# Final output tile of the feed-forward tail split into two column halves across GELU, down projection, residual add and scatter

A Trainium2 kernel in raw Bass, reviewed for correctness before it was run.

## The reference

~~~python
import numpy as np
import jax
import jax.numpy as jnp
def _softmax(x, axis=-1):
    return jax.nn.softmax(x, axis=axis)
def _gelu(x):
    return jax.nn.gelu(x, approximate=True)
def _silu(x):
    return jax.nn.silu(x)
def _sigmoid(x):
    return jax.nn.sigmoid(x)
def _layernorm(x, axis=-1, eps=1e-05):
    m = jnp.mean(x, axis=axis, keepdims=True)
    v = jnp.var(x, axis=axis, keepdims=True)
    return (x - m) / jnp.sqrt(v + eps)
def _scatter_add(tgt, idx, src, axis=0):
    return tgt.at[idx].add(src)
def _segment_sum(src, seg, n):
    return jax.ops.segment_sum(src, seg, n)
kernel_name = 'mk_flamingo_gated_d1_seqx_r8_39692e'
def setup_inputs(seed: int=0):
    np.random.seed(seed)
    _w = jnp.asarray
    def _rec_inputs():
        import jax
        import jax.numpy as jnp
        _rk = jax.random.key(seed)
        x = -0.0003929 + 0.9999 * jax.random.normal(jax.random.fold_in(_rk, 1), (32, 64, 512), jnp.float32)
        _lenS = 64 - jax.random.randint(jax.random.fold_in(_rk, 7), (32,), 0, max(1, 64 // 4) + 1, jnp.int32)
        _lenS2 = 64 - jax.random.randint(jax.random.fold_in(_rk, 8), (32,), 0, max(1, 64 // 4) + 1, jnp.int32)
        _ctx_1024P = jax.random.normal(jax.random.fold_in(_rk, 11), (32, 16, 128), jnp.float32)
        _ctx_1024c = jax.random.dirichlet(jax.random.fold_in(_rk, 511), 0.3 * jnp.ones((16,), jnp.float32), (32, 64))
        _ctx_1024t = jnp.einsum('bsk,bkd->bsd', _ctx_1024c, _ctx_1024P)
        _ctx_1024t = _ctx_1024t * jax.lax.rsqrt(jnp.mean(jnp.square(_ctx_1024t)) + 1e-12) * 0.953939
        ctx_1024 = -1.39393e-06 + 0.999914 * (_ctx_1024t + 0.3 * jax.random.normal(jax.random.fold_in(_rk, 611), (32, 64, 128), jnp.float32))
        _g = jax.random.normal(jax.random.fold_in(_rk, 9001), (2, 1), jnp.float32)
        _g = jnp.sign(_g) * jnp.maximum(jnp.abs(_g), 1.0) + (_g == 0) * 1.0
        g_xattn = _g[0]
        g_ffn = _g[1]
        return (x, ctx_1024, g_xattn, g_ffn)
    x, ctx_1024, g_xattn, g_ffn = _rec_inputs()
    def _L0_xattn_setup():
        import jax, jax.numpy as jnp
        import numpy as np
        import math
        DIM_V = 64
        key = jax.random.key(seed)
        k1, k2, k3, k4, k5, k6 = jax.random.split(key, 6)
        B, C, N, M = (8, DIM_V, 512, 128)
        pcd_up = jax.random.normal(k1, (B, C, N), dtype=jnp.float32)
        pcd_down = jax.random.normal(k2, (B, C, M), dtype=jnp.float32)
        s = 1.0 / math.sqrt(C)
        Wq = jax.random.normal(k3, (C, C), dtype=jnp.float32) * s
        Wk = jax.random.normal(k4, (C, C), dtype=jnp.float32) * s
        Wv = jax.random.normal(k5, (C, C), dtype=jnp.float32) * s
        Wskip = jax.random.normal(k6, (C, C), dtype=jnp.float32) * s
        return {'pcd_up': pcd_up, 'pcd_down': pcd_down, 'Wq': Wq, 'Wk': Wk, 'Wv': Wv, 'Wskip': Wskip}
    _L0_xattn_all = _L0_xattn_setup()
    _L0_xattn_in = {k: v for k, v in _L0_xattn_all.items() if k in ('Wq', 'Wk', 'Wv', 'Wskip')}
    del _L0_xattn_all
    def _L0_ffn_setup():
        import jax, jax.numpy as jnp
        import numpy as np
        B, L, H, Dh, M = (4, 256, 16, 32, 128)
        D = H * Dh
        key = jax.random.key(seed)
        kx, ku, kd, kp = jax.random.split(key, 4)
        x = jax.random.normal(kx, (B, L, D), dtype=jnp.float32)
        up = jax.random.normal(ku, (H, Dh, M), dtype=jnp.float32)
        down = jax.random.normal(kd, (H, M, Dh), dtype=jnp.float32)
        perm = jax.random.permutation(kp, D)
        return {'x': x, 'up': up, 'down': down, 'perm': perm}
    _L0_ffn_all = _L0_ffn_setup()
    _L0_ffn_in = {k: v for k, v in _L0_ffn_all.items() if k in ('up', 'down', 'perm')}
    del _L0_ffn_all
    return {'x': x, 'ctx_1024': ctx_1024, 'g_xattn': g_xattn, 'g_ffn': g_ffn, 'L0_xattn_Wq': _L0_xattn_in['Wq'], 'L0_xattn_Wk': _L0_xattn_in['Wk'], 'L0_xattn_Wv': _L0_xattn_in['Wv'], 'L0_xattn_Wskip': _L0_xattn_in['Wskip'], 'L0_ffn_up': _L0_ffn_in['up'], 'L0_ffn_down': _L0_ffn_in['down'], 'L0_ffn_perm': _L0_ffn_in['perm']}
def reference(x, ctx_1024, g_xattn, g_ffn, L0_xattn_Wq, L0_xattn_Wk, L0_xattn_Wv, L0_xattn_Wskip, L0_ffn_up, L0_ffn_down, L0_ffn_perm):
    import jax
    import jax.numpy as jnp
    def _L0_xattn_ref(pcd_up, pcd_down, Wq, Wk, Wv, Wskip):
        import jax, jax.numpy as jnp
        import numpy as np
        import math
        DIM_V = 64
        q = jnp.einsum('oc,bcn->bon', Wq, pcd_up)
        k = jnp.einsum('oc,bcm->bom', Wk, pcd_down)
        v = jnp.einsum('oc,bcm->bom', Wv, pcd_down)
        C = q.shape[1]
        scale = jnp.sqrt(jnp.asarray(C, dtype=q.dtype))
        energy = jnp.einsum('bcn,bcm->bnm', q, k) / scale
        attention = jax.nn.softmax(energy, axis=-1)
        x = jnp.einsum('bnm,bcm->bcn', attention, v)
        skip = jnp.einsum('oc,bcn->bon', Wskip, pcd_up)
        return skip + x
    def _L0_ffn_ref(x, up, down, perm):
        import jax, jax.numpy as jnp
        import numpy as np
        B, L, H, Dh, M = (4, 256, 16, 32, 128)
        D = H * Dh
        b, l, Dm = x.shape
        h, d = (up.shape[0], up.shape[1])
        unperm = jnp.argsort(perm)
        t = x.reshape(b * l, Dm)
        t = t[:, perm]
        t = t.reshape(b * l, h, d)
        t = jnp.einsum('bhd,hdm->bhm', t, up)
        t = jax.nn.gelu(t, approximate=False)
        t = jnp.einsum('bhm,hmd->bhd', t, down)
        t = t.reshape(b * l, h * d)
        t = t[:, unperm]
        out = t.reshape(b, l, Dm)
        return out
    x = x + jnp.tanh(g_xattn[0]) * _L0_xattn_ref(_layernorm(x, axis=-1), ctx_1024, L0_xattn_Wq, L0_xattn_Wk, L0_xattn_Wv, L0_xattn_Wskip)
    x = x + jnp.tanh(g_ffn[0]) * _L0_ffn_ref(_layernorm(x, axis=-1), L0_ffn_up, L0_ffn_down, L0_ffn_perm)
    return x
_drawn_inputs = setup_inputs
def setup_inputs(seed=0):
    import zlib
    import numpy as np
    out = dict(_drawn_inputs(seed))
    spreads = {}
    factors = {}
    for name, (base, spread) in spreads.items():
        noise = np.random.default_rng([zlib.crc32(name.encode()), seed]).standard_normal(out[name].shape)
        drawn = base * np.exp(spread * noise) if base else spread * noise
        out[name] = jnp.asarray(drawn.astype(out[name].dtype))
    for name, factor in factors.items():
        out[name] = (out[name] * factor).astype(out[name].dtype)
    return out
~~~

## The kernel before

This version passed the check below.

~~~python
from contextlib import ExitStack
import concourse.bass as bass
from concourse import mybir
from concourse.alu_op_type import AluOpType as ALU
ACT = mybir.ActivationFunctionType
AX = mybir.AxisListType
F32 = mybir.dt.float32
F32R = mybir.dt.float32r
I32 = mybir.dt.int32
U32 = mybir.dt.uint32
EPS = 1e-5
def build_block(nc, x_head, x_rest, ctx, perm, gates, wq, wk, wv_t, wskip_t, up, down, out):
    P = 128
    N, HEAD_ROWS = x_head.shape
    ROWS = HEAD_ROWS + x_rest.shape[1]
    M = ctx.shape[1]
    C = wq.shape[0]
    HEADS, MH, DH = down.shape
    NT = N // P
    UNITS = HEADS // 2
    PAIRS = ROWS // P
    CH = 512
    CHUNKS = ROWS // CH
    PPC = CH // P
    HPT = P // DH
    PARTS = 3
    K_UP = PARTS * DH
    LATE = 2
    UNSTAGED = 6
    WARM_UP = 8
    SCALE = 1.0 / float(C) ** 0.5
    es = ExitStack()
    def sb(name, shape, dt=F32):
        return es.enter_context(nc.sbuf_tensor(name, shape, dt))
    def sem(name):
        return es.enter_context(nc.semaphore(name))
    with es:
        xt = sb("xt", [P, NT, ROWS])
        x_rows = sb("x_rows", [P, 4, N])
        stack_pairs = PAIRS - LATE
        with ExitStack() as below:
            def sb_below(name, shape):
                return below.enter_context(nc.sbuf_tensor(name, shape, F32))
            raw_floats = HPT * NT * MH + 7 * C
            sb_below("stack_head", [P, HPT * stack_pairs * N - raw_floats])
            up_raw = sb_below("up_raw", [K_UP, HPT, NT * MH])
            wv_raw = sb_below("wv_raw", [P, 2, C])
            ws_raw = sb_below("ws_raw", [P, 2, C])
            wk_sb = sb_below("wk_sb", [C, 2, C])
            wq_sb = sb_below("wq_sb", [C, C])
        stack = sb("stack", [P, HPT, stack_pairs, N], F32R)
        with ExitStack() as below:
            probs = [sb_below(f"probs{h}", [P, 4, M]) for h in range(2)]
            pn = [sb_below(f"pn{h}", [P, 4, M]) for h in range(2)]
            probs_t = [sb_below(f"probs_t{s}", [P, 2, NT, P]) for s in range(2)]
        late = sb("late", [P, HPT, LATE, N], F32R)
        x_stage = sb("x_stage", [P, 2, N])
        ctx_stage = [sb(f"ctx_stage{s}", [P, M]) for s in range(2)]
        xn_both = sb("xn", [P, 2, N])
        xn = [xn_both[:, s, :] for s in range(2)]
        x1 = [sb(f"x1_{s}", [P, N]) for s in range(2)]
        xn2 = sb("xn2", [P, N])
        kq = [sb(f"kq{s}", [P, 2, M]) for s in range(2)]
        vt = [sb(f"vt{s}", [P, 2, C]) for s in range(2)]
        high = [sb(f"high{s}", [P, NT, P], F32R) for s in range(2)]
        low = [sb(f"low{s}", [P, NT, P], F32R) for s in range(2)]
        neg_max = [sb(f"neg_max{h}", [P, 4]) for h in range(2)]
        sums = [sb(f"sums{h}", [P, 4]) for h in range(2)]
        inv_sum = [sb(f"inv_sum{h}", [P, 4]) for h in range(2)]
        bn1 = sb("bn1", [P, 6])
        bn2 = sb("bn2", [P, 6])
        stats1 = [sb(f"stats1_{s}", [P, 2]) for s in range(2)]
        stats2 = [sb(f"stats2_{s}", [P, 2]) for s in range(2)]
        var1 = sb("var1", [P, 1])
        var2 = sb("var2", [P, 1])
        rstd1 = [sb(f"rstd1_{s}", [P, 1]) for s in range(2)]
        rstd2 = [sb(f"rstd2_{s}", [P, 1]) for s in range(2)]
        minus_half = sb("minus_half", [P, 1])
        minus_one = sb("minus_one", [P, 1])
        eps = sb("eps", [P, 1])
        neg_mean2 = [sb(f"neg_mean2_{s}", [P, 1]) for s in range(2)]
        ident = sb("ident", [P, P])
        perm_sb = sb("perm_sb", [P, NT], I32)
        out_index = sb("out_index", [P, CHUNKS, NT], I32)
        gates_sb = sb("gates_sb", [P, 2])
        tanh_g = sb("tanh_g", [P, 2])
        wkq = sb("wkq", [P, 2, C])
        wv_sb = sb("wv_sb", [P, 2 * C])
        ws_sb = sb("ws_sb", [P, 2 * C])
        up_w = sb("up_w", [K_UP, HPT, NT * MH], F32R)
        down_sb = sb("down_sb", [P, HEADS, DH])
        hidden = [x_stage[:, :, :], x_rows[:, 0:2, :], xn_both[:, :, :], x_rows[:, 2:4, :]]
        wide = [es.enter_context(nc.psum_tensor(f"wide{b}", [P, 2, 512], F32)) for b in range(4)]
        (score_0, score_1), (kqv_bank, probs_t_0), (probs_t_1, x1_bank), (x_bank, xn2_bank) = \
            [[w[:, b, :] for b in range(2)] for w in wide]
        score_bank, probs_t_bank = [score_0, score_1], [probs_t_0, probs_t_1]
        def up_banks(c, u):
            if isinstance(c, int) and c == 0:
                return wide[u % 2]
            return wide[(0, 1, 3)[u % 3]]
        down_bank = [probs_t_1, x1_bank]
        s_perm = sem("perm_loaded")
        s_wkq = sem("wkq_loaded")
        s_gates = sem("gates_loaded")
        s_wvs = sem("wv_wskip_loaded")
        s_up = sem("up_loaded")
        s_down = sem("down_loaded")
        s_zero = sem("dve_zeroed")
        s_ident = sem("identity_made")
        s_half = sem("constants_set")
        s_index = sem("index_made")
        s_tanh = sem("tanh_made")
        s_wkq_mm = sem("wkq_multiplied")
        s_wkq_sb = sem("wkq_ready")
        s_wvs_sb = sem("wv_wskip_ready")
        s_up_high = sem("up_high_ready")
        s_up_low = sem("up_low_ready")
        s_down_sb = sem("down_ready")
        s_head = [sem(f"x_head_gathered{t}") for t in range(NT)]
        s_rest = sem("x_rest_gathered")
        s_xstage = [sem(f"x_staged{s}") for s in range(2)]
        s_cstage = [sem(f"ctx_staged{s}") for s in range(2)]
        s_t0 = sem("x_transposed")
        s_xevac = sem("x_rows_stored")
        s_bn1a = sem("bn1_done")
        s_st1 = sem("stats1_done")
        s_var1 = sem("var1_done")
        s_rstd1 = sem("rstd1_done")
        s_xn = sem("xn_ready")
        s_kqv = sem("kq_v_multiplied")
        s_kq_sb = sem("kq_stored")
        s_vt_sb = sem("v_stored")
        s_score = sem("scores_ready")
        s_max = sem("max_ready")
        s_exp = sem("exp_done")
        s_inv = sem("inv_sum_ready")
        s_pn = sem("probs_normalised")
        s_pt = sem("probs_transposed")
        s_pt_sb = [sem(f"probs_t_stored{h}") for h in range(2)]
        s_skip = sem("skip_done")
        s_att = sem("attention_done")
        s_x1 = sem("x1_ready")
        s_bn2a = sem("bn2_done")
        s_st2 = sem("stats2_done")
        s_var2 = sem("var2_done")
        s_neg = sem("neg_mean2_ready")
        s_rstd2 = sem("rstd2_ready")
        s_xn2 = sem("xn2_ready")
        s_x1t = sem("x1_transposed")
        s_x1t_sb = sem("x1_t_stored")
        s_xn2t = sem("xn2_transposed")
        s_high = sem("high_ready")
        s_low = sem("low_ready")
        s_stack = [sem(f"stacked{s}") for s in range(2)]
        s_upmm = sem("up_multiplied")
        s_gelu = sem("gelu_done")
        s_downmm = sem("down_multiplied")
        s_res = sem("result_ready")
        s_out = sem("result_stored")
        block = es.enter_context(nc.Block())
        def pipeline(engine, step, end):
            for i in range(-2, 4):
                step(i, i % 4)
            with engine.Fori(1, PAIRS // 4 - 1) as k:
                for slot in range(4):
                    step(4 * k + slot, slot)
            for i in range(PAIRS - 4, end):
                step(i, i % 4)
        def in_place(i):
            return not isinstance(i, int) or i not in (0, 1)
        def has(q):
            return not isinstance(q, int) or 0 <= q < PAIRS
        def past(q, least):
            return not isinstance(q, int) or q >= least
        def pair_rows(q):
            return bass.ds(q * P, P)
        def staged(q, s, first=0):
            return 8 * (q - s - first) + 16
        def store_probs_t(engine, copy, q, s, h):
            if has(q):
                engine.wait_ge(s_pt, 2 * q + h + 1)
                if past(q, 2):
                    engine.wait_ge(s_att, q - 1)
                copy(probs_t[s][:, :, 2 * h:2 * h + 2, :].rearrange("m b t n -> m b (t n)"),
                     probs_t_bank[h].rearrange("m (b n) -> m b n", b=2)).then_inc(s_pt_sb[h], 1)
        def store_x1_t(engine, copy, q):
            if has(q):
                engine.wait_ge(s_x1t, q + 1)
                copy(xt[:, :, pair_rows(q)], x_bank.rearrange("p (t r) -> p t r", t=NT)).then_inc(s_x1t_sb, 1)
        def store_high(engine, copy, q, s):
            if has(q):
                engine.wait_ge(s_xn2t, q + 1)
                if past(q, 2):
                    engine.wait_ge(s_stack[s], PARTS * 8 * (q - s))
                copy(high[s][:, :, :], xn2_bank.rearrange("p (t r) -> p t r", t=NT)).then_inc(s_high, 1)
        @block.sync
        def _(sp):
            sp.dma_start(perm_sb[:, :], perm).then_inc(s_perm, 16)
            sp.dma_start(wq_sb[:, :], wq).then_inc(s_wkq, 16)
            sp.dma_start(gates_sb[:, :], gates.to_broadcast([P, 2])).then_inc(s_gates, 16)
            def stage_x(q, s):
                if has(q) and past(q, UNSTAGED):
                    if past(q, UNSTAGED + 2):
                        sp.wait_ge(s_t0, q - 1)
                    sp.wait_ge(s_rest, 16 * NT)
                    sp.dma_start(x_stage[:, s, :].rearrange("n (t r) -> n t r", t=NT), xt[:, :, pair_rows(q)])\
                      .then_inc(s_xstage[s], 16)
            def stage_ctx(q, s):
                if has(q):
                    if past(q, 2):
                        sp.wait_ge(s_kqv, q - 1)
                    sp.dma_start(ctx_stage[s][:, :], ctx[pair_rows(q), :]).then_inc(s_cstage[s], 16)
            def step(i, slot):
                s = slot % 2
                stage_ctx(i + 2, s)
                if isinstance(i, int) and i == -2:
                    for b in range(2):
                        half = slice(b * C, (b + 1) * C)
                        sp.dma_start(wv_raw[half, b, :], wv_t).then_inc(s_wvs, 16)
                        sp.dma_start(ws_raw[half, b, :], wskip_t).then_inc(s_wvs, 16)
                if isinstance(i, int) and i == -1:
                    for part in range(PARTS):
                        sp.dma_start(up_raw[part * DH:(part + 1) * DH, :, :], up)\
                          .then_inc(s_up, 16)
                if isinstance(i, int) and i == 1:
                    sp.dma_start(down_sb[:, :, :], down.rearrange("h m d -> m h d")).then_inc(s_down, 16)
                if has(i - 3):
                    q, o = i - 3, 1 - s
                    sp.wait_ge(s_low, q + 1)
                    if isinstance(q, int) and q == PAIRS - LATE:
                        sp.wait_ge(s_att, PAIRS)
                    for part, src in enumerate((high, low, high)):
                        group = slice(part * DH, (part + 1) * DH)
                        if isinstance(q, int) and q >= PAIRS - LATE:
                            to = late[group, :, q - (PAIRS - LATE), :]
                        else:
                            to = stack[group, :, bass.ds(q, 1), :].rearrange("p g a n -> p g (a n)")
                        sp.dma_start(to.bitcast(F32), src[o][:, :, :].rearrange("p t r -> p (t r)").bitcast(F32))\
                          .then_inc(s_stack[o], 16)
                stage_x(i + 4, s)
            pipeline(sp, step, PAIRS + 3)
        @block.gpsimd
        def _(pool):
            pool.memset(ident[:, :], 0.0).then_inc(s_ident, 1)
            pool.memset(minus_half[:, :], -0.5).then_inc(s_half, 1)
            pool.memset(minus_one[:, :], -1.0).then_inc(s_half, 1)
            pool.memset(eps[:, :], EPS).then_inc(s_half, 1)
            pool.wait_ge(s_ident, 1)
            pool.affine_select(out=ident[:, :], in_=ident[:, :], compare_op=ALU.not_equal, fill=1.0,
                               base=0, pattern=[[-1, P]], channel_multiplier=1).then_inc(s_ident, 1)
            pool.wait_ge(s_perm, 16)
            for t in range(NT):
                pool.indirect_dma_start(
                    xt[:, t, 0:HEAD_ROWS], None, x_head,
                    bass.IndirectOffsetOnAxis(ap=perm_sb[:, t:t + 1].bitcast(U32), axis=0)).then_inc(s_head[t], 16)
            def gather_rest(t):
                pool.indirect_dma_start(
                    xt[:, t, HEAD_ROWS:ROWS], None, x_rest,
                    bass.IndirectOffsetOnAxis(ap=perm_sb[:, t:t + 1].bitcast(U32), axis=0)).then_inc(s_rest, 16)
            pool.wait_ge(s_half, 3)
            def rstd(var, stats, to, done_var, done, q):
                pool.tensor_tensor(var[:, :], stats[:, 1:2], eps[:, :], ALU.add).then_inc(done_var, 1)
                pool.wait_ge(done_var, q + 1)
                pool.tensor_tensor(to[:, :], var[:, :], minus_half[:, :], ALU.pow).then_inc(done, 1)
            def normalise(q, h):
                if has(q):
                    pool.wait_ge(s_inv, 2 * q + h + 1)
                    if past(q, 1):
                        pool.wait_ge(s_pt, 2 * q + h - 1)
                    pool.tensor_tensor(pn[h][:, :, :], probs[h][:, :, :],
                                       inv_sum[h][:, :].unsqueeze(2).to_broadcast([P, 4, M]),
                                       ALU.mult).then_inc(s_pn, 1)
            def step(i, slot):
                s = slot % 2
                if has(i - 2):
                    q = i - 2
                    pool.wait_ge(s_st2, q + 1)
                    if past(q, 1):
                        pool.wait_ge(s_xn2t, q)
                    pool.tensor_tensor(neg_mean2[s][:, :], stats2[s][:, 0:1], minus_one[:, :], ALU.mult).then_inc(s_neg, 1)
                    rstd(var2, stats2[s], rstd2[s], s_var2, s_rstd2, q)
                    pool.wait_ge(s_half, 3)
                    pool.wait_ge(s_rstd2, q + 1)
                    pool.wait_ge(s_neg, q + 1)
                    pool.tensor_scalar(xn2[:, :].rearrange("p (t d g) -> p t g d", t=NT, g=HPT),
                                       x1[s][:, :].rearrange("p (t g d) -> p t g d", t=NT, g=HPT), neg_mean2[s][:, 0:1], rstd2[s][:, 0:1],
                                       ALU.add, ALU.mult).then_inc(s_xn2, 1)
                if has(i + 1):
                    q, o = i + 1, 1 - s
                    pool.wait_ge(s_st1, q + 1)
                    rstd(var1, stats1[o], rstd1[o], s_var1, s_rstd1, q)
                if isinstance(i, int) and i == -1:
                    gather_rest(0)
                    gather_rest(1)
                if isinstance(i, int) and i == 0:
                    gather_rest(2)
                normalise(i, 0)
                normalise(i, 1)
                if isinstance(i, int) and i == 0:
                    gather_rest(3)
            pipeline(pool, step, PAIRS + 2)
            pool.wait_ge(s_index, CHUNKS)
            for c in range(CHUNKS):
                for t in range(NT):
                    tile = c * NT + t
                    pool.wait_ge(s_res, tile + 1)
                    pool.indirect_dma_start(
                        out, bass.IndirectOffsetOnAxis(ap=out_index[:, c, t:t + 1].bitcast(U32), axis=0),
                        xt[:, t, c * CH:(c + 1) * CH], None).then_inc(s_out, 16)
            pool.wait_ge(s_out, 16 * CHUNKS * NT)
        @block.tensor
        def _(pe):
            pe.wait_ge(s_ident, 2)
            pe.wait_ge(s_wkq, 48)
            pe.matmul(kqv_bank[:, 0:C], wk_sb[:, :, :].rearrange("o b c -> o (b c)"), wq_sb[:, :],
                      start=True, stop=True).then_inc(s_wkq_mm, 1)
            def warm(count):
                for _ in range(count):
                    pe.matmul(xn2_bank[:, 0:P], ident[:, :], ident[:, :], start=True, stop=True)
            warm(WARM_UP)
            def transposes(to, of, cols=P):
                for t in range(NT):
                    last = pe.transpose(to[:, t * P:(t + 1) * P], of(t), ident[:, :])
                return last
            def scores(q, s, h):
                if has(q):
                    if h == 0:
                        if not past(q, 1):
                            pe.wait_ge(s_zero, 1)
                        pe.wait_ge(s_xn, q + 1)
                        pe.wait_ge(s_kq_sb, 2 * q + 2)
                    if past(q, 1):
                        pe.wait_ge(s_exp, 2 * q + h - 1)
                    for j in range(2):
                        t = 2 * h + j
                        last = pe.matmul(score_bank[h][:, j * 2 * M:(j + 1) * 2 * M], xn[s][:, t * P:(t + 1) * P],
                                         kq[s][:, :, :].rearrange("c b m -> c (b m)"), start=True, stop=True)
                    last.then_inc(s_score, 1)
            def probs_transposes(q, h):
                if has(q):
                    pe.wait_ge(s_pn, 2 * q + h + 1)
                    if past(q, 1):
                        pe.wait_ge(s_pt_sb[h], q)
                    for j in range(2):
                        for b in range(2):
                            at = (2 * b + j) * P
                            last = pe.transpose(probs_t_bank[h][:, at:at + P], pn[h][:, 2 * j + b, :], ident[:, :])
                    last.then_inc(s_pt, 1)
            def x_transposes(q, s):
                if has(q):
                    if past(q, 4):
                        pe.wait_ge(s_x1t_sb, q - 3)
                    elif past(q, 1):
                        pe.wait_ge(s_xevac, q)
                    if past(q, UNSTAGED):
                        pe.wait_ge(s_xstage[s], staged(q, s, UNSTAGED))
                        transposes(x_bank, lambda t: x_stage[:, s, t * P:(t + 1) * P]).then_inc(s_t0, 1)
                    else:
                        if q == PPC:
                            pe.wait_ge(s_rest, 16 * NT)
                        for t in range(NT):
                            if q == 0:
                                pe.wait_ge(s_head[t], 16)
                            last = pe.transpose(x_bank[:, t * P:(t + 1) * P], xt[:, t, q * P:(q + 1) * P], ident[:, :])
                        last.then_inc(s_t0, 1)
            def kq_and_v(q, s):
                if has(q):
                    pe.wait_ge(s_cstage[s], staged(q, s))
                    if past(q, 1):
                        pe.wait_ge(s_kq_sb, 2 * q)
                        pe.wait_ge(s_vt_sb, q)
                    else:
                        pe.wait_ge(s_wkq_sb, 2)
                        pe.wait_ge(s_wvs_sb, 2)
                    pe.matmul(kqv_bank[:, 0:M], wkq[:, :, :].rearrange("c b e -> c (b e)"), ctx_stage[s][:, :],
                              start=True, stop=True)
                    pe.matmul(kqv_bank[:, M:M + 2 * C], ctx_stage[s][:, :], wv_sb[:, :],
                              start=True, stop=True).then_inc(s_kqv, 1)
            def skip(q, s):
                if has(q):
                    if past(q, 1):
                        pe.wait_ge(s_x1, q)
                    pe.matmul(x1_bank, ws_sb[:, :], xn[s], start=True, stop=False,
                              skip_group_check=True).then_inc(s_skip, 1)
            def attention(q, s):
                if has(q):
                    pe.wait_ge(s_vt_sb, q + 1)
                    pe.wait_ge(s_pt_sb[0], q + 1)
                    pe.wait_ge(s_pt_sb[1], q + 1)
                    for b in range(2):
                        last = pe.matmul(x1_bank[b * C:(b + 1) * C, :], vt[s][:, b, :],
                                         probs_t[s][:, b, :, :].rearrange("m t n -> m (t n)"),
                                         start=False, stop=True, skip_group_check=True)
                    last.then_inc(s_att, 1)
            def x1_transposes(q, s):
                if has(q):
                    pe.wait_ge(s_x1, q + 1)
                    if has(q + 3):
                        pe.wait_ge(s_xevac, q + 4)
                    else:
                        pe.wait_ge(s_x1t_sb, q)
                    transposes(x_bank, lambda t: x1[s][:, t * P:(t + 1) * P]).then_inc(s_x1t, 1)
            def xn2_transposes(q):
                if has(q):
                    pe.wait_ge(s_xn2, q + 1)
                    if past(q, 1):
                        pe.wait_ge(s_low, q)
                    transposes(xn2_bank, lambda t: xn2[:, t * P:(t + 1) * P]).then_inc(s_xn2t, 1)
            def step(i, slot):
                s, o = slot % 2, (slot + 1) % 2
                scores(i, s, 0)
                probs_transposes(i - 1, 0)
                scores(i, s, 1)
                x1_transposes(i - 2, s)
                probs_transposes(i - 1, 1)
                if not isinstance(i, int) or i != 0:
                    kq_and_v(i + 1, o)
                skip(i - 1, o)
                attention(i - 1, o)
                if in_place(i):
                    x_transposes(i + 2, s)
                xn2_transposes(i - 2)
                if isinstance(i, int) and i == -1:
                    kq_and_v(1, 1)
                    x_transposes(2, 0)
                    warm(WARM_UP // 4)
                if isinstance(i, int) and i == 0:
                    x_transposes(3, 1)
            pipeline(pe, step, PAIRS)
            def up_unit(c, u):
                t, j = u // 2, u % 2
                if not isinstance(c, int) or c > 0 or u >= 2:
                    back = 2 if u < 2 or isinstance(c, int) and c == 0 else 3
                    pe.wait_ge(s_gelu, c * UNITS + u + 1 - back)
                for e in range(2):
                    g = 2 * j + e
                    w = up_w[:, g, t * MH:(t + 1) * MH]
                    rows = slice(t * P, (t + 1) * P)
                    if isinstance(c, int) and c == CHUNKS - 1:
                        last = pe.matmul(up_banks(c, u)[:, e, 0:LATE * P], w,
                                         stack[0:K_UP, g, PAIRS - 2 * LATE:PAIRS - LATE, rows], start=True, stop=True)
                        last = pe.matmul(up_banks(c, u)[:, e, LATE * P:CH], w, late[0:K_UP, g, :, rows],
                                         start=True, stop=True)
                    else:
                        last = pe.matmul(up_banks(c, u)[:, e, :], w, stack[0:K_UP, g, bass.ds(c * PPC, PPC), rows],
                                         start=True, stop=True)
                last.then_inc(s_upmm, 1)
            def down_tile(c, t):
                pe.wait_ge(s_gelu, c * UNITS + 2 * t + 2)
                if not isinstance(c, int) or c > 0 or t >= 2:
                    pe.wait_ge(s_res, c * NT + t - 1)
                for g in range(HPT):
                    last = pe.matmul(down_bank[t % 2][g * DH:(g + 1) * DH, :], down_sb[:, t * HPT + g, :],
                                     hidden[(2 * t + g // 2) % 4][:, g % 2, :],
                                     start=True, stop=True, skip_group_check=True)
                last.then_inc(s_downmm, 1)
            def stacked(c):
                for s in range(2):
                    pe.wait_ge(s_stack[s], (c + 1) * (PPC // 2 * PARTS * 16))
            def chunk(c):
                last = isinstance(c, int) and c + 1 == CHUNKS
                for t in range(NT):
                    if t + 1 < NT:
                        up_unit(c, 2 * t + 3)
                    if t + 2 < NT:
                        up_unit(c, 2 * t + 4)
                    if t + 1 == NT and not last:
                        up_unit(c + 1, 1)
                    down_tile(c, t)
                    if t + 2 == NT and not last:
                        stacked(c + 1)
                        up_unit(c + 1, 0)
                if not last:
                    up_unit(c + 1, 2)
            a, z = PAIRS - 2, PAIRS - 1
            probs_transposes(z, 0)
            pe.wait_ge(s_up_low, HPT)
            stacked(0)
            pe.wait_ge(s_exp, 2 * PAIRS)
            up_unit(0, 0)
            x1_transposes(a, a % 2)
            probs_transposes(z, 1)
            pe.wait_ge(s_vt_sb, PAIRS)
            pe.wait_ge(s_pt_sb[0], PAIRS)
            up_unit(0, 1)
            skip(z, z % 2)
            up_unit(0, 2)
            attention(z, z % 2)
            up_unit(0, 3)
            pe.wait_ge(s_down_sb, 1)
            down_tile(0, 0)
            up_unit(0, 4)
            xn2_transposes(a)
            x1_transposes(z, z % 2)
            up_unit(0, 5)
            down_tile(0, 1)
            up_unit(0, 6)
            up_unit(0, 7)
            xn2_transposes(z)
            down_tile(0, 2)
            stacked(1)
            up_unit(1, 0)
            up_unit(1, 1)
            down_tile(0, 3)
            pe.wait_ge(s_x1t_sb, PAIRS)
            pe.wait_ge(s_low, PAIRS)
            up_unit(1, 2)
            with pe.Fori(1, CHUNKS - 2) as c:
                chunk(c)
            chunk(CHUNKS - 2)
            chunk(CHUNKS - 1)
        @block.scalar
        def _(act):
            for b in range(2):
                act.dma_start(wk_sb[:, b, :], wk).then_inc(s_wkq, 16)
            act.wait_ge(s_gates, 16)
            act.activation(tanh_g[:, :], gates_sb[:, :], ACT.Tanh).then_inc(s_tanh, 1)
            act.wait_ge(s_wkq_mm, 1)
            act.activation(wkq[0:C, 0, :], kqv_bank[0:C, 0:C], ACT.Copy, scale=SCALE).then_inc(s_wkq_sb, 1)
            act.activation(wkq[C:P, 1, :], kqv_bank[C:P, 0:C], ACT.Copy, scale=SCALE).then_inc(s_wkq_sb, 1)
            def exps(q, h):
                if has(q):
                    act.wait_ge(s_max, 2 * q + h + 1)
                    if past(q, 1):
                        act.wait_ge(s_pn, 2 * q + h - 1)
                    for g in range(4):
                        last = act.activation(probs[h][:, g, :], score_bank[h][:, g * M:(g + 1) * M], ACT.Exp,
                                              bias=neg_max[h][:, g:g + 1], accum_out=sums[h][:, g:g + 1])
                    last.then_inc(s_exp, 1)
            def store_kq(q, s):
                if has(q):
                    act.wait_ge(s_kqv, q + 1)
                    if past(q, 2):
                        act.wait_ge(s_score, 2 * q - 2)
                    for b in range(2):
                        half = slice(b * C, (b + 1) * C)
                        act.activation(kq[s][half, b, :], kqv_bank[half, 0:M], ACT.Copy).then_inc(s_kq_sb, 1)
            def store_v(q, s):
                if has(q):
                    if past(q, 2):
                        act.wait_ge(s_att, q - 1)
                    act.activation(vt[s][:, :, :].rearrange("m b c -> m (b c)"), kqv_bank[:, M:M + 2 * C], ACT.Copy)\
                       .then_inc(s_vt_sb, 1)
            def store_x(q, slot):
                if has(q):
                    act.wait_ge(s_t0, q + 1)
                    if past(q, 4):
                        act.wait_ge(s_x1, q - 3)
                    act.activation(x_rows[:, slot, :], x_bank, ACT.Copy).then_inc(s_xevac, 1)
            def copy(to, of):
                return act.activation(to, of, ACT.Copy)
            def step(i, slot):
                s, o = slot % 2, (slot + 1) % 2
                exps(i, 0)
                store_probs_t(act, copy, i - 1, o, 1)
                if not isinstance(i, int) or i != 0:
                    store_kq(i + 1, o)
                store_x1_t(act, copy, i - 2)
                exps(i, 1)
                if not isinstance(i, int) or i != 0:
                    store_v(i + 1, o)
                if in_place(i):
                    store_x(i + 2, (slot + 2) % 4)
                if isinstance(i, int) and i == -1:
                    store_kq(1, 1)
                    store_v(1, 1)
                    store_x(2, 2)
                    act.wait_ge(s_up, 16 * PARTS)
                    act.activation(up_w[:, :, :], up_raw[:, :, :], ACT.Copy).then_inc(s_up_high, 1)
                if isinstance(i, int) and i == 0:
                    store_x(3, 3)
                store_high(act, copy, i - 2, s)
            pipeline(act, step, PAIRS)
            def gelus(c):
                for u in range(UNITS):
                    act.wait_ge(s_upmm, c * UNITS + u + 1)
                    if not isinstance(c, int) or u >= 4:
                        act.wait_ge(s_downmm, c * NT + u // 2 - 1)
                    elif u == 1:
                        act.wait_ge(s_x1, PAIRS - 2)
                    elif u == 2:
                        act.wait_ge(s_skip, PAIRS)
                    elif u == 3:
                        act.wait_ge(s_x1, PAIRS)
                    act.activation(hidden[u % 4], up_banks(c, u)[:, :, :], ACT.Gelu).then_inc(s_gelu, 1)
            gelus(0)
            with act.Fori(1, CHUNKS) as c:
                gelus(c)
        @block.vector
        def _(dve):
            dve.memset(kq[0][0:C, 1, :], 0.0)
            dve.memset(kq[0][C:P, 0, :], 0.0)
            dve.memset(kq[1][0:C, 1, :], 0.0)
            dve.memset(kq[1][C:P, 0, :], 0.0)
            for w in (wkq, wv_raw, ws_raw):
                dve.memset(w[0:C, 1, :], 0.0)
                last = dve.memset(w[C:P, 0, :], 0.0)
            last.then_inc(s_zero, 1)
            dve.wait_ge(s_zero, 1)
            dve.wait_ge(s_tanh, 1)
            dve.wait_ge(s_wvs, 64)
            for to, w in ((wv_sb, wv_raw), (ws_sb, ws_raw)):
                dve.tensor_scalar(to[:, :], w[:, :, :].rearrange("p b c -> p (b c)"), tanh_g[:, 0:1], None, ALU.mult)\
                   .then_inc(s_wvs_sb, 1)
            dve.wait_ge(s_perm, 16)
            for c in range(CHUNKS):
                dve.tensor_scalar(out_index[:, c, :], perm_sb[:, :], float(c * N), None, ALU.add)\
                   .then_inc(s_index, 1)
            def maxima(q, h):
                if has(q):
                    dve.wait_ge(s_score, 2 * q + h + 1)
                    dve.tensor_reduce(neg_max[h][:, :], score_bank[h].rearrange("n (g m) -> n g m", g=4),
                                      AX.X, ALU.max, negate=True).then_inc(s_max, 1)
            def inverses(q, h):
                if has(q):
                    dve.wait_ge(s_exp, 2 * q + h + 1)
                    dve.reciprocal(inv_sum[h][:, :], sums[h][:, :]).then_inc(s_inv, 1)
            def aggregate(bn, stats, done_bn, done, q):
                if has(q):
                    dve.wait_ge(s_zero, 1)
                    dve.wait_ge(done_bn, q + 1)
                    dve.bn_aggr(stats[:, :], bn[:, :]).then_inc(done, 1)
            def x_stats(q, slot):
                if has(q):
                    dve.wait_ge(s_xevac, q + 1)
                    if past(q, 1):
                        dve.wait_ge(s_st1, q)
                    if past(q, 2):
                        dve.wait_ge(s_xn, q - 1)
                    dve.bn_stats(bn1[:, :], x_rows[:, slot, :]).then_inc(s_bn1a, 1)
            def layernorm(q, slot):
                if has(q):
                    s = slot % 2
                    dve.wait_ge(s_rstd1, q + 1)
                    if past(q, 2):
                        dve.wait_ge(s_skip, q - 1)
                    dve.tensor_scalar(xn[s], x_rows[:, slot, :], stats1[s][:, 0:1], rstd1[s][:, 0:1],
                                      ALU.subtract, ALU.mult).then_inc(s_xn, 1)
            def residual(q, slot):
                if has(q):
                    dve.wait_ge(s_att, q + 1)
                    if past(q, 2):
                        dve.wait_ge(s_x1t, q - 1)
                        dve.wait_ge(s_xn2, q - 1)
                    dve.tensor_tensor(x1[slot % 2][:, :], x_rows[:, slot, :], x1_bank, ALU.add).then_inc(s_x1, 1)
            def x1_stats(q, s):
                if has(q):
                    dve.wait_ge(s_x1, q + 1)
                    if past(q, 1):
                        dve.wait_ge(s_st2, q)
                    dve.bn_stats(bn2[:, :], x1[s][:, :]).then_inc(s_bn2a, 1)
            def store_low(q, s):
                if has(q):
                    dve.wait_ge(s_high, q + 1)
                    dve.tensor_tensor(low[s][:, :, :], xn2_bank.rearrange("p (t r) -> p t r", t=NT),
                                      high[s][:, :, :].bitcast(F32), ALU.subtract).then_inc(s_low, 1)
            def up_low(g):
                last_copy = slice((PARTS - 1) * DH, K_UP)
                dve.wait_ge(s_up_high, 1)
                dve.tensor_tensor(up_w[last_copy, g, :], up_raw[last_copy, g, :],
                                  up_w[last_copy, g, :].bitcast(F32), ALU.subtract).then_inc(s_up_low, 1)
            def step(i, slot):
                s, o = slot % 2, (slot + 1) % 2
                if isinstance(i, int) and i == 0:
                    x_stats(1, 1)
                    aggregate(bn1, stats1[1], s_bn1a, s_st1, 1)
                    maxima(0, 0)
                    layernorm(1, 1)
                    maxima(0, 1)
                    inverses(0, 0)
                    up_low(0)
                    up_low(1)
                    inverses(0, 1)
                    up_low(2)
                    return
                x1_stats(i - 2, s)
                maxima(i, 0)
                aggregate(bn2, stats2[s], s_bn2a, s_st2, i - 2)
                x_stats(i + 1, (slot + 1) % 4)
                aggregate(bn1, stats1[o], s_bn1a, s_st1, i + 1)
                store_low(i - 3, o)
                store_probs_t(dve, dve.tensor_copy, i - 1, o, 0)
                maxima(i, 1)
                inverses(i, 0)
                if isinstance(i, int) and i == 1:
                    up_low(3)
                layernorm(i + 1, (slot + 1) % 4)
                residual(i - 1, (slot - 1) % 4)
                inverses(i, 1)
                if isinstance(i, int) and i == PAIRS - 4:
                    dve.wait_ge(s_down, 16)
                    dve.tensor_scalar(down_sb[:, :, :], down_sb[:, :, :], tanh_g[:, 1:2], None, ALU.mult)\
                       .then_inc(s_down_sb, 1)
            pipeline(dve, step, PAIRS)
            def result(c, t):
                dve.wait_ge(s_downmm, c * NT + t + 1)
                tile = xt[:, t:t + 1, bass.ds(c * CH, CH)]
                dve.tensor_tensor(tile, down_bank[t % 2].rearrange("p (a r) -> p a r", a=1), tile, ALU.add)\
                   .then_inc(s_res, 1)
            a, z = PAIRS - 2, PAIRS - 1
            store_probs_t(dve, dve.tensor_copy, z, z % 2, 0)
            x1_stats(a, a % 2)
            store_x1_t(dve, dve.tensor_copy, a)
            aggregate(bn2, stats2[a % 2], s_bn2a, s_st2, a)
            store_probs_t(dve, dve.tensor_copy, z, z % 2, 1)
            store_low(a - 1, z % 2)
            residual(z, z % 4)
            x1_stats(z, z % 2)
            dve.wait_ge(s_x1t_sb, PPC)
            result(0, 0)
            aggregate(bn2, stats2[z % 2], s_bn2a, s_st2, z)
            store_high(dve, dve.tensor_copy, a, a % 2)
            store_x1_t(dve, dve.tensor_copy, z)
            store_low(a, a % 2)
            result(0, 1)
            store_high(dve, dve.tensor_copy, z, z % 2)
            store_low(z, z % 2)
            result(0, 2)
            result(0, 3)
            dve.wait_ge(s_x1t_sb, PAIRS)
            with dve.Fori(1, CHUNKS) as c:
                for t in range(NT):
                    result(c, t)
def kernel(x, ctx_1024, g_xattn, g_ffn, L0_xattn_Wq, L0_xattn_Wk, L0_xattn_Wv, L0_xattn_Wskip,
           L0_ffn_up, L0_ffn_down, L0_ffn_perm):
    import numpy as np
    from concourse import bacc
    from concourse.bass_utils import run_bass_kernel_spmd
    batches, channels, n = x.shape
    rows = batches * channels
    head = 512
    dh, mh = L0_ffn_up.shape[1:]
    xt = np.asarray(x).reshape(rows, n).T
    ins = {
        "x_head": xt[:, :head],
        "x_rest": xt[:, head:],
        "ctx": np.asarray(ctx_1024).reshape(rows, -1),
        "perm": np.asarray(L0_ffn_perm).astype(np.int32).reshape(n // 128, 128).T,
        "gates": np.concatenate([np.asarray(g_xattn), np.asarray(g_ffn)]).reshape(1, 2),
        "wq": L0_xattn_Wq,
        "wk": L0_xattn_Wk,
        "wv_t": np.asarray(L0_xattn_Wv).T,
        "wskip_t": np.asarray(L0_xattn_Wskip).T,
        "up": np.asarray(L0_ffn_up).reshape(n // 128, 128 // dh, dh, mh)\
            .transpose(2, 1, 0, 3).reshape(dh, 128 // dh, -1),
        "down": L0_ffn_down,
    }
    nc = bacc.Bacc("TRN2", target_bir_lowering=False, num_devices=1)
    arrays, args = {}, {}
    for name, a in ins.items():
        a = np.ascontiguousarray(a)
        arrays[f"in_{name}"] = a
        args[name] = nc.dram_tensor(f"in_{name}", a.shape, mybir.dt.from_np(a.dtype), kind="ExternalInput").ap()
    chunk = 512
    out = nc.dram_tensor("out_0", (rows // chunk * n, chunk), F32, kind="ExternalOutput").ap()
    build_block(nc, out=out, **args)
    r = run_bass_kernel_spmd(nc, [arrays], core_ids=[0])
    y = r.results[0]["out_0"].reshape(rows // chunk, n, chunk)
    return np.ascontiguousarray(y.transpose(0, 2, 1)).reshape(batches, channels, n)
~~~

## The change

The end of the kernel is a serial chain: the last GELUs, the down projection, the residual add and the output scatter each wait for a full 512-column tile. The change cuts tile `LAST_TILE` into two 256-column halves, so that the second half's GELU overlaps the first half's down projection, and the first half's add and scatter overlap the second half's matmuls. The last chunk is peeled out of the ScalarE and VectorE loops. A second index table, `half_index`, addresses the output as half-width rows so that each half can be scattered by itself.

~~~diff
--- before.py
+++ after.py
@@ -21,8 +21,9 @@
     PAIRS = ROWS // P
     CH = 512
     CHUNKS = ROWS // CH
     PPC = CH // P
+    LAST_TILE = CHUNKS * NT - 1
     HPT = P // DH
     PARTS = 3
     K_UP = PARTS * DH
     LATE = 2
@@ -81,8 +82,9 @@
         neg_mean2 = [sb(f"neg_mean2_{s}", [P, 1]) for s in range(2)]
         ident = sb("ident", [P, P])
         perm_sb = sb("perm_sb", [P, NT], I32)
         out_index = sb("out_index", [P, CHUNKS, NT], I32)
+        half_index = sb("half_index", [P, 2], I32)
         gates_sb = sb("gates_sb", [P, 2])
         tanh_g = sb("tanh_g", [P, 2])
         wkq = sb("wkq", [P, 2, C])
         wv_sb = sb("wv_sb", [P, 2 * C])
@@ -167,8 +169,10 @@
             for i in range(PAIRS - 4, end):
                 step(i, i % 4)
         def in_place(i):
             return not isinstance(i, int) or i not in (0, 1)
+        def half_rows(part):
+            return slice(part * CH // 2, (part + 1) * CH // 2)
         def has(q):
             return not isinstance(q, int) or 0 <= q < PAIRS
         def past(q, least):
             return not isinstance(q, int) or q >= least
@@ -298,17 +302,23 @@
                 normalise(i, 1)
                 if isinstance(i, int) and i == 0:
                     gather_rest(3)
             pipeline(pool, step, PAIRS + 2)
-            pool.wait_ge(s_index, CHUNKS)
+            pool.wait_ge(s_index, CHUNKS + 2)
+            def scatter(to, index, of):
+                pool.indirect_dma_start(to, bass.IndirectOffsetOnAxis(ap=index.bitcast(U32), axis=0), of, None)\
+                    .then_inc(s_out, 16)
             for c in range(CHUNKS):
                 for t in range(NT):
-                    tile = c * NT + t
-                    pool.wait_ge(s_res, tile + 1)
-                    pool.indirect_dma_start(
-                        out, bass.IndirectOffsetOnAxis(ap=out_index[:, c, t:t + 1].bitcast(U32), axis=0),
-                        xt[:, t, c * CH:(c + 1) * CH], None).then_inc(s_out, 16)
-            pool.wait_ge(s_out, 16 * CHUNKS * NT)
+                    if c * NT + t < LAST_TILE:
+                        pool.wait_ge(s_res, c * NT + t + 1)
+                        scatter(out, out_index[:, c, t:t + 1], xt[:, t, c * CH:(c + 1) * CH])
+            for part in range(2):
+                pool.wait_ge(s_res, LAST_TILE + part + 1)
+                rows = half_rows(part)
+                scatter(out.rearrange("n (h r) -> (n h) r", h=2), half_index[:, part:part + 1],
+                        xt[:, NT - 1, (CHUNKS - 1) * CH + rows.start:(CHUNKS - 1) * CH + rows.stop])
+            pool.wait_ge(s_out, 16 * (CHUNKS * NT + 1))
         @block.tensor
         def _(pe):
             pe.wait_ge(s_ident, 2)
             pe.wait_ge(s_wkq, 48)
@@ -445,16 +455,23 @@
                         last = pe.matmul(up_banks(c, u)[:, e, :], w, stack[0:K_UP, g, bass.ds(c * PPC, PPC), rows],
                                          start=True, stop=True)
                 last.then_inc(s_upmm, 1)
             def down_tile(c, t):
-                pe.wait_ge(s_gelu, c * UNITS + 2 * t + 2)
+                halved = isinstance(c, int) and c * NT + t == LAST_TILE
+                if not halved:
+                    pe.wait_ge(s_gelu, c * UNITS + 2 * t + 2)
                 if not isinstance(c, int) or c > 0 or t >= 2:
                     pe.wait_ge(s_res, c * NT + t - 1)
-                for g in range(HPT):
-                    last = pe.matmul(down_bank[t % 2][g * DH:(g + 1) * DH, :], down_sb[:, t * HPT + g, :],
-                                     hidden[(2 * t + g // 2) % 4][:, g % 2, :],
-                                     start=True, stop=True, skip_group_check=True)
-                last.then_inc(s_downmm, 1)
+                for part in range(2 if halved else 1):
+                    rows = slice(0, CH)
+                    if halved:
+                        rows = half_rows(part)
+                        pe.wait_ge(s_gelu, c * UNITS + 2 * t + 2 * (part + 1))
+                    for g in range(HPT):
+                        last = pe.matmul(down_bank[t % 2][g * DH:(g + 1) * DH, rows], down_sb[:, t * HPT + g, :],
+                                         hidden[(2 * t + g // 2) % 4][:, g % 2, rows],
+                                         start=True, stop=True, skip_group_check=True)
+                    last.then_inc(s_downmm, 1)
             def stacked(c):
                 for s in range(2):
                     pe.wait_ge(s_stack[s], (c + 1) * (PPC // 2 * PARTS * 16))
             def chunk(c):
@@ -570,10 +587,10 @@
                 if isinstance(i, int) and i == 0:
                     store_x(3, 3)
                 store_high(act, copy, i - 2, s)
             pipeline(act, step, PAIRS)
-            def gelus(c):
-                for u in range(UNITS):
+            def gelus(c, units=UNITS):
+                for u in range(units):
                     act.wait_ge(s_upmm, c * UNITS + u + 1)
                     if not isinstance(c, int) or u >= 4:
                         act.wait_ge(s_downmm, c * NT + u // 2 - 1)
                     elif u == 1:
@@ -583,10 +600,18 @@
                     elif u == 3:
                         act.wait_ge(s_x1, PAIRS)
                     act.activation(hidden[u % 4], up_banks(c, u)[:, :, :], ACT.Gelu).then_inc(s_gelu, 1)
             gelus(0)
-            with act.Fori(1, CHUNKS) as c:
+            with act.Fori(1, CHUNKS - 1) as c:
                 gelus(c)
+            gelus(CHUNKS - 1, UNITS - 2)
+            for part in range(2):
+                for u in (UNITS - 2, UNITS - 1):
+                    if part == 0:
+                        act.wait_ge(s_upmm, (CHUNKS - 1) * UNITS + u + 1)
+                        act.wait_ge(s_downmm, LAST_TILE - 1)
+                    act.activation(hidden[u % 4][:, :, half_rows(part)],
+                                   up_banks(CHUNKS - 1, u)[:, :, half_rows(part)], ACT.Gelu).then_inc(s_gelu, 1)
         @block.vector
         def _(dve):
             dve.memset(kq[0][0:C, 1, :], 0.0)
             dve.memset(kq[0][C:P, 0, :], 0.0)
@@ -605,8 +630,11 @@
             dve.wait_ge(s_perm, 16)
             for c in range(CHUNKS):
                 dve.tensor_scalar(out_index[:, c, :], perm_sb[:, :], float(c * N), None, ALU.add)\
                    .then_inc(s_index, 1)
+            for part in range(2):
+                dve.tensor_scalar(half_index[:, part:part + 1], perm_sb[:, NT - 1:NT], 2.0,
+                                  float(2 * (CHUNKS - 1) * N + part), ALU.mult, ALU.add).then_inc(s_index, 1)
             def maxima(q, h):
                 if has(q):
                     dve.wait_ge(s_score, 2 * q + h + 1)
                     dve.tensor_reduce(neg_max[h][:, :], score_bank[h].rearrange("n (g m) -> n g m", g=4),
@@ -717,11 +745,18 @@
             store_low(z, z % 2)
             result(0, 2)
             result(0, 3)
             dve.wait_ge(s_x1t_sb, PAIRS)
-            with dve.Fori(1, CHUNKS) as c:
+            with dve.Fori(1, CHUNKS - 1) as c:
                 for t in range(NT):
                     result(c, t)
+            for t in range(NT - 1):
+                result(CHUNKS - 1, t)
+            for part in range(2):
+                dve.wait_ge(s_downmm, LAST_TILE + part + 1)
+                rows = half_rows(part)
+                tile = xt[:, NT - 1, (CHUNKS - 1) * CH + rows.start:(CHUNKS - 1) * CH + rows.stop]
+                dve.tensor_tensor(tile, down_bank[(NT - 1) % 2][:, rows], tile, ALU.add).then_inc(s_res, 1)
 def kernel(x, ctx_1024, g_xattn, g_ffn, L0_xattn_Wq, L0_xattn_Wk, L0_xattn_Wv, L0_xattn_Wskip,
            L0_ffn_up, L0_ffn_down, L0_ffn_perm):
     import numpy as np
     from concourse import bacc
~~~

## The check

The check is the build for the chip, then a run in the instruction-level simulator with its race detector on. The run must end, and the outputs must be finite and agree with the reference within bounds. The ways it can end:

A. it passes
B. a data race: two accesses to the same memory (SBUF, PSUM or DRAM) that nothing orders, a PSUM bank conflict among them
C. a semaphore race: a wait that different increments can meet, or an increment or clear that is not ordered with a wait and can change what the wait sees
D. deadlock or hang: instructions wait on each other for ever, whether the build finds the cycle, the simulator stops, or the run times out
E. NaN or inf turns up in an output or on the way
F. wrong values: finite, but they differ from the reference by more than the check allows
G. a read of memory that was never written or still holds another tile's data, or an access out of bounds
H. the build refuses the kernel: no space, an operand or instruction that the hardware rules do not allow, or a check of the builder such as low-precision accumulation
I. the chip stops the program with an error

## The review, before the run

The sizes are ROWS=2048, PAIRS=16, CHUNKS=4, NT=4, UNITS=8 and LAST_TILE=15. The halves are columns 0:256 and 256:512.

**Semaphore counts**
- `s_gelu`: `gelus(CHUNKS - 1, UNITS - 2)` ends at 30. Half 0 brings it to 32 and half 1 to 34. PE waits for `c * UNITS + 2 * t + 2 * (part + 1)`, which is 32 and then 34. The highest `up_unit` wait is 24+8-3=29, so none can stall.
- `s_downmm`: tiles 0..14 give 15 and the halves give 16 and 17. VectorE waits for `LAST_TILE + part + 1`, which is 16 and 17.
- `s_res`: it also reaches 16 and 17, which match the Pool waits.
- `s_out`: 15+2 scatters give 272, equal to `16 * (CHUNKS * NT + 1)`.
- `s_index`: 4+2 meets `CHUNKS + 2`.
- Each compute counter has one incrementing engine, and no cycle of waits appears.

**Peeled GELU chunk**
- `c` is now the integer 3, so `if not isinstance(c, int) or u >= 4` drops the `s_downmm` wait for u=0..3. The chunk-0 branches that run instead are already satisfied.
- The reuse of `hidden` is still ordered by PE program order. `up_unit(3, 0)` and `up_unit(3, 1)` follow `down_tile(2, 2)`, the last reader of `hidden[0]` and `hidden[1]`. `up_unit(3, 2)` and `up_unit(3, 3)` follow `down_tile(2, 3)`, the last reader of the other two.
- `s_upmm` therefore covers the dropped waits. The old kernel already relies on this kind of order when ctx_stage is reloaded after `s_kqv`.
- For u=6,7, `act.wait_ge(s_downmm, LAST_TILE - 1)` is 14, so tile 13, the previous reader of `hidden[2]` and `hidden[3]`, has finished.

**SBUF between the halves**
- ScalarE writes columns 256:512 of `hidden` while PE reads 0:256, so the bytes are disjoint. The old kernel already has two engines writing interleaved strided parts of `probs_t`.
- The two `xt` halves are disjoint, and each scatter waits for its own add.

**Up banks**
- Units 6 and 7 of chunk 3 lie in `wide[0]` and `wide[1]`. PE writes neither again, so the split ScalarE reads are safe.

**Down bank, the place that deserves the least trust**
- Both halves go to `down_bank[3 % 2]`, which is `x1_bank`, one 2 KiB bank. Half 0 fills fp32 columns 0:256 and half 1 fills 256:512.
- The wait before the loop, `pe.wait_ge(s_res, c * NT + t - 1)`, is 14. It orders only tile 13's read before tile 15's writes.
- After half 0, PE raises `s_downmm` to 16. VectorE then runs `dve.tensor_tensor(tile, down_bank[(NT - 1) % 2][:, rows], tile, ALU.add)` on the low columns of all four quadrants.
- PE's only wait before half 1 is `s_gelu` at 34, which comes from ScalarE. Half 1's GELUs do not depend on half 0's add, and no PE wait names `s_res` at 16. PE can therefore write columns 256:512 of each quadrant while VectorE reads columns 0:256 of the same bank.
- The bytes do not overlap, but the bank does. The Trainium skill's "PSUM — Partial Sum Buffer" reports a collision for a TensorE write against a VectorE read in one bank and quadrant even at disjoint columns, and says to guard by bank, not by address.
- Everywhere else the kernel hands over a whole bank before another engine touches it: `s_low` before `xn2_bank`, `s_exp` before the score banks, and `s_kq_sb` with `s_vt_sb` before `kqv_bank`.
- Safe forms are half 1 in the other down bank once tile 14 is read (`s_res` at 15), or a wait for `s_res` at 16 before half 1.

**Written bits**
- Half 1's `start=True` clears bits, not data. Half 0 never accumulates again, so the values stand.

**Indices and layout**
- `out` viewed as (4096, 256) has row `2*(c*N + perm) + part`. The table computes `perm*2 + 3072 + part`, which is exact in fp32.
- The merged dimension has a uniform stride of 256, and `half_index` is written before use.

**Space**
- The large tensors take about 206 KiB of roughly 208 KiB per partition. The small ones fit in the rest, and the new one is 8 bytes.

**Numerics**
- Each column gets the same operations as before.

Chances: A 0.17, B 0.74, C 0.01, D 0.01, E 0.005, F 0.02, G 0.01, H 0.03, I 0.005.

Forecast: B

## The result

The version failed with a data race.

~~~text
PsumBankConflict: PSUM bank conflict (core 0): PE WRITE(wide2) and the earlier DVE READ(wide2) both use PSUM bank 5, partitions 0-31, and nothing orders them: the earlier instruction is DVE instruction #236 and engine PE is only synchronized with DVE instructions through #234. Two engines may not access one 2048-byte PSUM bank within the same 32-partition quadrant at the same time, reads included and whether or not their bytes overlap (here partitions 0-127 on DVE and 0-31 on PE): the bank is one single-ported RAM per partition and the hardware does not arbitrate. On trn2 the NEFF runs to completion and NRT reports TRAINIUM_NC_ERROR_TYPE_PSUM_COLLISION (NRT_EXEC_COMPLETED_WITH_ERR, code 1004), a colliding read can return corrupted data and a colliding Activation or DVE write is mostly dropped; measured for every pairing of a PE write, an Activation read or write and a DVE read or write in one block, clean across quadrants and across banks. Order the two with a semaphore wait, or put them on different banks. (neuron-cc's scheduler fences such pairs, in a pass concourse does not run; Tile serializes the accesses to each PSUM bank.)
Prior Instruction I-2699 : DVE TensorTensor wait:S[down_multiplied]>=16 out=[dt.float32@xt_set+7680:[[8192, 128], [1, 256]]] in=[dt.float32@wide2_set+512:[[1024, 128], [1, 256]], dt.float32@xt_set+7680:[[8192, 128], [1, 256]]] op=AluOpType.add  update:S[result_ready]++1
Current Instruction I-1611 :  PE Matmult wait:S[gelu_done]>=34 out=[dt.float32@wide2_set+768:[[1024, 32], [1, 256]]] in=[dt.float32@xn_set+256:[[1024, 128], [1, 256]], dt.float32@down_sb_set+384:[[512, 128], [1, 32]]] start_tensor_calc=True stop_tensor_calc=True tile_size=(128, 32) tile_position=(0, 0) 
~~~

## The repair

A later version passed the same check. Against the failing version:

~~~diff
--- before.py
+++ after.py
@@ -466,8 +466,10 @@
                     if halved:
                         rows = half_rows(part)
                         pe.wait_ge(s_gelu, c * UNITS + 2 * t + 2 * (part + 1))
+                    if part == 1:
+                        pe.wait_ge(s_res, c * NT + t)
                     for g in range(HPT):
-                        last = pe.matmul(down_bank[t % 2][g * DH:(g + 1) * DH, rows], down_sb[:, t * HPT + g, :],
+                        last = pe.matmul(down_bank[(t + part) % 2][g * DH:(g + 1) * DH, rows], down_sb[:, t * HPT + g, :],
                                          hidden[(2 * t + g // 2) % 4][:, g % 2, rows],
                                          start=True, stop=True, skip_group_check=True)
                     last.then_inc(s_downmm, 1)
@@ -755,7 +757,7 @@
                 dve.wait_ge(s_downmm, LAST_TILE + part + 1)
                 rows = half_rows(part)
                 tile = xt[:, NT - 1, (CHUNKS - 1) * CH + rows.start:(CHUNKS - 1) * CH + rows.stop]
-                dve.tensor_tensor(tile, down_bank[(NT - 1) % 2][:, rows], tile, ALU.add).then_inc(s_res, 1)
+                dve.tensor_tensor(tile, down_bank[(NT - 1 + part) % 2][:, rows], tile, ALU.add).then_inc(s_res, 1)
 def kernel(x, ctx_1024, g_xattn, g_ffn, L0_xattn_Wq, L0_xattn_Wk, L0_xattn_Wv, L0_xattn_Wskip,
            L0_ffn_up, L0_ffn_down, L0_ffn_perm):
     import numpy as np
~~~

## Which parts matter

Each of these was run through the same check:

- only the part of the repair at lines 469 to 470 (from `for g in range(HPT):`) of the failing version: gave wrong values ("output 0 (32, 64, 512): relative error 2.401e-01 (under 2e-2 is asked for); farthest at (28, 18, 217): 163.517822265625 for -88.56633758544922")
- only the part of the repair at lines 758 to 758 (from `dve.tensor_tensor(tile, down_bank[(NT - 1) % 2][:, rows], tile, ALU.ad`) of the failing version: failed with a data race, as before

## Why

**Fault.** `down_tile(3, 3)` puts both halves of tile 15 in one PSUM bank. `down_bank[t % 2]` with t=3 is `x1_bank`, the second bank of `wide[2]`. Half 0 fills columns 0:256 and half 1 fills columns 256:512.

After half 0, PE raises `s_downmm` to 16. That releases VectorE's `dve.tensor_tensor(tile, down_bank[(NT - 1) % 2][:, rows], tile, ALU.add)`, which reads columns 0:256. Before half 1, PE waits only on `pe.wait_ge(s_gelu, c * UNITS + 2 * t + 2 * (part + 1))`, which is 24+6+4=34.

That count comes from ScalarE, whose half-1 GELUs do not depend on VectorE's half-0 add. PE's last wait on VectorE is `pe.wait_ge(s_res, c * NT + t - 1)`, which is 14 and covers adds only up to tile 13. Nothing orders half 1's writes after the half-0 read.

**Match with the message.** The prior instruction waits for `down_multiplied` at 16 and reads `wide2_set+512` for 256 columns, which is the half-0 add. The current one waits for `gelu_done` at 34 and writes `wide2_set+768` at partitions 0-31, which is the first matmul (g=0) of half 1. Bank 5 is the second bank of `wide2`.

The adds for tiles 13, 14 and half 0 follow one another in VectorE's code. If the half-0 add is #236, then #234 is tile 13's add. That fits PE's wait for `s_res` at 14.

**Repair.** It has three lines of effect:

- `down_bank[(t + part) % 2]` on PE sends half 1 to `probs_t_1`, which is the other bank of `wide[2]`.
- `pe.wait_ge(s_res, c * NT + t)` waits for 15, so tile 14's add has finished reading `probs_t_1` before half 1 overwrites it.
- `down_bank[(NT - 1 + part) % 2]` on VectorE reads half 1 from where PE now puts it.

Half 0's add and half 1's matmuls may still overlap, but they now use different banks. This is a cure, not a silencing.

**What the partial runs decide.**

- With only the PE part, no race is reported, but the values are wrong. VectorE still reads columns 256:512 of `x1_bank`, where the last data written was tile 13's down projection. The reported worst point (28, 18, 217) is row 28*64+18=1810. That is column 274 of chunk 3, inside the second half.
- With only the VectorE line, PE still writes half 1 into `x1_bank` with nothing ordering it after the half-0 read, and the race stays.
- So the PE part removes the conflict, and the VectorE line is needed to keep the answer right.

By the code, dropping the new wait would leave tile 14's read of `probs_t_1` unordered with half 1's writes (not run). A wait for `s_res` at 16 with the bank unchanged should also order the pair, at the cost of the overlap (not run).

**Unrelated lines.** The repair leaves `half_index`, the split scatter, the peeled ScalarE loop and the counts 272, 17 and 34 as they were, and the repaired version passes with them. `start=True` on half 1 plays no part, since half 0 never accumulates again.

**Not settled.** The runs do not show whether the two instructions would overlap in time on hardware.

## On a chip

Yes, it can do harm: the Trainium skill's "PSUM — Partial Sum Buffer" reports that a TensorE write against a VectorE read in one bank and quadrant raises `PSUM_COLLISION` (status 1004) even at disjoint columns, and that the colliding read mostly returns wrong data. Here that could corrupt the first half of tile 15. The harm arises only if the two accesses actually meet in time, and no hardware run is shown.

## The review in hindsight

The review found the fault and chose the right letter. The deciding step was to ask which PE wait covers the half-0 add and to find "no PE wait names `s_res` at 16". It then judged the overlap by bank instead of by bytes, after noting that the two column ranges are disjoint.

Its first safe form, half 1 in the other down bank once `s_res` reaches 15, is the repair that passed. It did not mention that VectorE's read must move to that bank too, which the PE-only run shows to be necessary.

One line is too broad: "Each compute counter has one incrementing engine". It holds for `s_gelu`, `s_downmm`, `s_res` and `s_index`, but `s_x1t_sb` and `s_high` are raised by ScalarE in the pipeline and by VectorE in the tail. That had no bearing on the forecast.

## What to carry to other kernels

When a PSUM tile is split so that one engine drains the first part while TensorE fills the second, check the order by bank and quadrant, not by columns. Work out the highest count the writer has waited for from the reading engine, directly or through another engine, and see whether it covers the read of the earlier part. If the parts go to alternating banks, wait for the last reader of the other bank, and change the writer's and the reader's bank index together: here, one without the other gave either wrong values or the same race.
